# A change to a kernel

A Trainium2 kernel in raw Bass. Each change is traced through the code before it is run; then its result is given, and at the end why.

## The inputs

The reference program's inputs, by name, type and shape:

~~~text
L0_attn_x: float32 [4, 2048, 512]
L0_attn_ocr_context: float32 [4, 1024, 512]
L0_attn_Wq: float32 [512, 512]
L0_attn_bq: float32 [512]
L0_attn_Wk: float32 [512, 512]
L0_attn_bk: float32 [512]
L0_attn_Wv: float32 [512, 512]
L0_attn_bv: float32 [512]
L0_attn_Wo: float32 [512, 512]
L0_attn_bo: float32 [512]
L0_attn_ocr_bias: float32 [512]
L0_ffn_weight: float32 [512, 512]
L0_ffn_bias: float32 [512]
~~~

## The kernel

This version passes the check below. Parts that the changes do not touch are left out, as marked.

~~~python
import itertools
import math
from contextlib import ExitStack
import concourse.bass as bass
from concourse import mybir
F32 = mybir.dt.float32
F32R = mybir.dt.float32r
FP8 = mybir.dt.float8e4
ALU = mybir.AluOpType
ACT = mybir.ActivationFunctionType
AX = mybir.AxisListType
P = 128
D = 512
KB = D // P
B, S = 4, 2048
CH = 512
TT = CH // P
NCH = B * S // CH
QC = S // CH
HD = 32
HG = 4
NHG = D // (HG * HD)
NG = NHG * B
KT = S // P
SCALE = 1.0 / math.sqrt(HD)
BAND_R, BAND_V = 2, 0.1
EPS = 1e-5
FP6_MAX, QBLK, Q_EPS = 7.5, 32, 1e-30
NB = D // QBLK
GRID = 64.0
def at_least(eng, sem, value):
    if isinstance(value, int) and value <= 0:
        return
    eng.wait_ge(sem, value)
def f32(ap):
    return ap.bitcast(F32)
def build(nc, x, wq, wk, wv, wo, bq, bk, bv, bo, ocr_bias, ffn_w, ffn_b, out):
    x_ch = x.rearrange("(c t p) d -> c p t d", t=TT, p=P)
    out_ch = out.rearrange("(c t p) d -> c p t d", t=TT, p=P)
    def dram(name, shape):
        return nc.dram_tensor(name, shape, F32, kind="Internal").ap()
# ... lines 42 to 50 left out
    ctx = ExitStack()
    with ctx:
        def sem(name):
            return ctx.enter_context(nc.semaphore(name))
        ident = ctx.enter_context(nc.sbuf_tensor("ident", [P, P], F32))
        band_f = ctx.enter_context(nc.sbuf_tensor("band_f", [P, P + 2 * BAND_R], F32))
# ... lines 57 to 60 left out
def blocks(ap):
    return ap.rearrange("p t (b k) -> p t b k", k=QBLK)
# ... lines 63 to 73 left out
LN_STEPS = TT + 6
def project(nc, sem, ident, band_f, x_ch, wq, wk, wv, wo, bq, bk, bv, bo, ocr_bias, ffn_w,
# ... lines 76 to 88 left out
    NP = 3 * KB
    RING = 4
    ctx = ExitStack()
    with ctx:
        def sb(name, shape, dt=F32):
            return ctx.enter_context(nc.sbuf_tensor(name, shape, dt))
# ... lines 95 to 110 left out
        ps_t = ctx.enter_context(nc.psum_tensor("ps_t", [P, KB, CH], F32))
        ps_p = ctx.enter_context(nc.psum_tensor("ps_p", [P, RING, CH], F32))
        block = ctx.enter_context(nc.Block())
        @block.gpsimd
        def _(pool):
            nc.gpsimd.memset(ident[:], 0.0).then_inc(consts, 1)
            nc.gpsimd.memset(band_f[:], math.exp(BAND_V)).then_inc(consts, 1)
            nc.gpsimd.memset(eps[:], EPS).then_inc(consts, 1)
            pool.wait_ge(consts, 3)
            nc.gpsimd.affine_select(out=ident[:], in_=ident[:], compare_op=ALU.not_equal, fill=1.0, base=0,
                                    pattern=[[-1, P]], channel_multiplier=1).then_inc(consts, 1)
            nc.gpsimd.affine_select(out=band_f[:], in_=band_f[:], compare_op=ALU.is_ge, fill=1.0, base=0,
                                    pattern=[[1, P + 2 * BAND_R]], channel_multiplier=-1).then_inc(consts, 1)
            pool.wait_ge(consts, 5)
            nc.gpsimd.affine_select(out=band_f[:], in_=band_f[:], compare_op=ALU.is_ge, fill=1.0, base=2 * BAND_R,
                                    pattern=[[-1, P + 2 * BAND_R]], channel_multiplier=1).then_inc(consts, 1)
            def add_bias(c):
                pool.wait_ge(x_loaded, 16 * c + 16)
                at_least(pool, xb_out, 16 * c)
                nc.gpsimd.tensor_tensor(xb[:], xin[:], bo_row[:].unsqueeze(1).to_broadcast([P, TT, D]),
                                        ALU.add).then_inc(xb_ready, 1)
            pool.wait_ge(bo_loaded, 16)
            add_bias(0)
            add_bias(1)
            pool.wait_ge(wo_hi_done, 1)
            nc.gpsimd.tensor_tensor(wo_lo[:], wo_raw, f32(wo_hi[:]), ALU.subtract).then_inc(wo_split, 1)
            with pool.Fori(2, NCH) as c:
                add_bias(c)
        @block.sync
        def _(sp):
            sp.dma_start(xin[:], x_ch[0]).then_inc(x_loaded, 16)
            for n, w in enumerate((wq, wk, wv)):
                sp.dma_start(w_raw[:, n], w.rearrange("(k p) n -> p k n", p=P)).then_inc(w_loaded[n], 16)
                if n > 0:
                    continue
                for m, b in enumerate((bq, bk, ocr_bias)):
                    sp.dma_start(bias[:, m, :], b).then_inc(b_loaded, 16)
                sp.dma_start(bv_row[:], bv.partition_broadcast(P)).then_inc(b_loaded, 16)
                sp.dma_start(bo_row[:], bo.partition_broadcast(P)).then_inc(bo_loaded, 16)
            def store_xb(c):
                sp.wait_ge(xb_ready, c + 1)
                sp.dma_start(xb_d[c], xb[:]).then_inc(xb_out, 16)
            def load_x(c):
                store_xb(c - 1)
                sp.wait_ge(xhat_ready, TT * c)
                sp.dma_start(xin[:], x_ch[c]).then_inc(x_loaded, 16)
            def chunk(c, more, first=False):
                for n in range(2 * NHG):
                    if n == 0 and first:
                        sp.wait_ge(w_split, 1)
                        sp.dma_start(fw, ffn_w.rearrange("(t p) k -> p t k", p=P)).then_inc(fw_loaded, 16)
                    if n == 3 and first:
                        sp.wait_ge(w_split, 2)
                        sp.dma_start(wo_raw, wo.rearrange("(k p) n -> p k n", p=P)).then_inc(wo_loaded, 16)
                    if n == 2 * NHG - 2 and more:
                        load_x(c + 2)
                    hi_d, lo_d = (q_hi_d, q_lo_d) if n < NHG else (k_hi_d, k_lo_d)
                    sp.wait_ge(bank_free, RING + NP * c + n + 1)
                    sp.dma_start(hi_d[n % NHG * NCH + c], f32(s_hi[:, n % RING])).then_inc(part_out[n % RING], 16)
                    sp.dma_start(lo_d[n % NHG * NCH + c], f32(s_lo[:, n % RING])).then_inc(part_out[n % RING], 16)
                sp.wait_ge(bank_free, RING + NP * c + NP)
                for g in range(NHG):
                    sp.dma_start(v_d[g * NCH + c].rearrange("t p d -> p t d"),
                                 v_st[:, :, g * P:(g + 1) * P]).then_inc(v_out, 16)
                if first:
                    sp.wait_ge(wd_lo_done, KB)
                    sp.dma_start(wd_hi_d, f32(wd_hi[:])).then_inc(late_out, 16)
                    sp.dma_start(wd_lo_d, f32(wd_lo[:])).then_inc(late_out, 16)
                    sp.wait_ge(wo_split, 1)
                    sp.dma_start(wo_hi_d, f32(wo_hi[:])).then_inc(late_out, 16)
                    sp.dma_start(wo_lo_d, f32(wo_lo[:])).then_inc(late_out, 16)
            load_x(1)
            chunk(0, True, True)
            with sp.Fori(1, NCH - 2) as c:
                chunk(c, True)
            chunk(NCH - 2, False)
            store_xb(NCH - 1)
            chunk(NCH - 1, False)
            sp.wait_ge(late_out, 64)
            sp.wait_ge(xb_out, 16 * NCH)
            for s in part_out:
                sp.wait_ge(s, 64 * NCH)
            sp.wait_ge(v_out, 16 * NHG * NCH)
        @block.vector
        def _(v):
            v.sem_inc(bank_free, RING)
            def moments(c):
                v.wait_ge(x_loaded, 16 * c + 16)
                for t in range(TT):
                    nc.vector.bn_stats(stats[:, t, :], xin[:, t, :]).then_inc(ln_steps, 1)
                ln_variance(nc, v, ln_steps, LN_STEPS * c + TT, stats, mom)
# ... lines 202 to 209 left out
            def split_w(n):
                v.wait_ge(w_hi_done, n + 1)
                nc.vector.tensor_tensor(w_lo[:, n], w_raw[:, n], f32(w_hi[:, n]), ALU.subtract).then_inc(w_split, 1)
            def fw_scales():
                v.wait_ge(fw_loaded, 16)
                nc.vector.tensor_reduce(peak[:], blocks(fw), AX.X, ALU.max, apply_absolute_value=True).then_inc(fw_quant, 1)
                v.wait_ge(fw_quant, 1)
                nc.vector.tensor_scalar(qs[:], peak[:], GRID / FP6_MAX, GRID * Q_EPS, ALU.mult, ALU.max).then_inc(fw_quant, 1)
                v.wait_ge(fw_quant, 2)
                nc.vector.reciprocal(qr[:], qs[:]).then_inc(fw_quant, 1)
            def fw_round():
                v.wait_ge(fw_quant, 3)
                nc.vector.tensor_tensor(blocks(fw_q[:]), blocks(fw), qr[:].unsqueeze(3).to_broadcast([P, TT, NB, QBLK]),
                                        ALU.mult, saturate=False).then_inc(fw_quant, 1)
            def fw_scale_back():
                v.wait_ge(fw_quant, 4)
                nc.vector.tensor_tensor(blocks(fw_d[:]), blocks(fw_q[:]), qs[:].unsqueeze(3).to_broadcast([P, TT, NB, QBLK]),
                                        ALU.mult).then_inc(fw_quant, 1)
            def fw_parts():
                for k in range(KB):
                    v.wait_ge(wd_hi_done, k + 1)
                    nc.vector.tensor_tensor(wd_lo[:, k, :], ps_t[:, k, :], f32(wd_hi[:, k, :]),
                                            ALU.subtract).then_inc(wd_lo_done, 1)
            def chunk(c, more, split_w=lambda n: None, first=False):
# ... lines 234 to 238 left out
                for n in range(2 * NHG):
# ... lines 240 to 250 left out
                    nc.vector.scalar_tensor_tensor(
                        out=s_lo[:, n % RING], in0=ps_p[:, n % RING], scalar=bias[:, n // NHG, n % NHG:n % NHG + 1],
                        in1=f32(s_hi[:, n % RING]), op0=ALU.add, op1=ALU.subtract).then_inc(bank_free, 1)
                at_least(v, v_out, 16 * NHG * c)
                for t in range(TT):
                    if t == 0 and first:
# ... lines 257 to 269 left out
        @block.scalar
        def _(act):
            def std_of(c):
                act.wait_ge(ln_steps, LN_STEPS * c + LN_STEPS)
                nc.scalar.activation(std[:], mom[:, 3, :], ACT.Sqrt, bias=eps[:], scale=1.0 / D).then_inc(std_ready, 1)
            def split_w(n):
                act.wait_ge(w_loaded[n], 16)
                nc.scalar.activation(w_hi[:, n], w_raw[:, n], ACT.Copy).then_inc(w_hi_done, 1)
            def chunk(c, more, split_w=lambda n: None, first=False):
                split_w(0)
                for k in range(KB):
                    act.wait_ge(turned, KB * c + k + 1)
                    if k == 0:
                        at_least(act, proj_done, NP * c)
                    nc.scalar.activation(x_hi[:, k, :], ps_t[:, k, :], ACT.Copy).then_inc(xt_hi, 1)
                for n in range(2 * NHG):
                    if n in (1, 5):
                        split_w(n // 4 + 1)
                    if n == 3 and more:
                        std_of(c + 1)
                    act.wait_ge(proj_done, NP * c + n + 1)
                    at_least(act, part_out[n % RING], 64 * c + 32 * (n // RING))
                    nc.scalar.activation(s_hi[:, n % RING], ps_p[:, n % RING], ACT.Identity,
                                         bias=bias[:, n // NHG, n % NHG:n % NHG + 1]).then_inc(part_hi, 1)
                if first:
                    act.wait_ge(wo_loaded, 16)
                    nc.scalar.activation(wo_hi[:], wo_raw, ACT.Copy).then_inc(wo_hi_done, 1)
                    for k in range(KB):
                        act.wait_ge(wd_turned, k + 1)
                        nc.scalar.activation(wd_hi[:, k, :], ps_t[:, k, :], ACT.Copy).then_inc(wd_hi_done, 1)
            act.wait_ge(consts, 6)
            std_of(0)
            act.wait_ge(bias_ready, 1)
            chunk(0, True, split_w, True)
            with act.Fori(1, NCH - 1) as c:
                chunk(c, True)
            chunk(NCH - 1, False)
        @block.tensor
        def _(pe):
            def turn(c):
                pe.wait_ge(xhat_ready, TT * c + TT)
                if not isinstance(c, int):
                    pe.wait_ge(wd_lo_done, KB)
                for k in range(KB):
                    for t in range(TT):
                        last = nc.tensor.transpose(ps_t[:, k, t * P:(t + 1) * P], xhat[:, t, k * P:(k + 1) * P], ident[:])
                    last.then_inc(turned, 1)
            def turn_weights():
                pe.wait_ge(fw_quant, 5)
                for k in range(KB):
                    for t in range(TT):
                        last = nc.tensor.transpose(ps_t[:, k, t * P:(t + 1) * P], fw_d[:, t, k * P:(k + 1) * P], ident[:])
                    last.then_inc(wd_turned, 1)
            def products(c, n):
                if n % 4 == 0:
                    pe.wait_ge(w_split, n // 4 + 1)
                pe.wait_ge(bank_free, NP * c + n + 1)
                for k in range(KB):
                    if n == 0:
                        pe.wait_ge(xt_lo, KB * c + k + 1)
                    if n < 2 * NHG:
                        w, cols = n // NHG, slice(n % NHG * P, n % NHG * P + P)
                        terms = ((w_hi[:, w, k, cols], x_hi[:, k, :]), (w_hi[:, w, k, cols], x_lo[:, k, :]),
                                 (w_lo[:, w, k, cols], x_hi[:, k, :]))
                    else:
                        toks = slice(n % TT * P, n % TT * P + P)
                        terms = ((x_hi[:, k, toks], w_hi[:, 2, k, :]), (x_hi[:, k, toks], w_lo[:, 2, k, :]),
                                 (x_lo[:, k, toks], w_hi[:, 2, k, :]))
                    for j, (lhs, rhs) in enumerate(terms):
                        last = nc.tensor.matmul(ps_p[:, n % RING], lhs, rhs, start=(k == 0 and j == 0),
                                                stop=(k == KB - 1 and j == 2))
                last.then_inc(proj_done, 1)
            pe.wait_ge(consts, 6)
            turn(0)
            for n in range(NP):
                if n == 10:
                    turn_weights()
                products(0, n)
            with pe.Fori(1, NCH) as c:
                turn(c)
                for n in range(NP):
                    products(c, n)
def attend(nc, sem, ident, band_f, q_hi_d, q_lo_d, k_hi_d, k_lo_d, v_d, o_hi_d, o_lo_d, sum_d, rec_d):
    NU = NG * QC
    ST = NU * KT
    NM = ST // 2
    LEAD = 4
    ROWS = 3 * HD
    RING_S, RING_M = 3, 3
    MAXES = HG * TT * QC
    TURN_AFTER = 8
    SLOTS = 8
    PAIRS = KT // 2
    MERGES = PAIRS // 2 - 1
    SUM_AT = (4, 6)
    NDEN = HG * CH // P
    q_loaded = [sem(f"q_loaded{i}") for i in range(QC)]
    k_loaded = [sem(f"k_loaded{i}") for i in range(QC)]
    v_loaded = [sem(f"v_loaded{i}") for i in range(QC)]
    ones_set, max_scored, max_taken, max_row, shift_loaded = (
        sem("ones_set"), sem("max_scored"), sem("max_taken"), sem("max_row"), sem("shift_loaded"))
    scored, p_ready, banded, paired = sem("scored"), sem("p_ready"), sem("banded"), sem("paired")
    merged = [sem(f"merged{i}") for i in range(2)]
    pv_done, sum_done, o_copied, sum_copied, o_out, sum_out = (
        sem("pv_done"), sem("sum_done"), sem("o_copied"), sem("sum_copied"), sem("o_out"), sem("sum_out"))
    den_loaded, den_inverted, rec_out, rec_loaded = (
        sem("den_loaded"), sem("den_inverted"), sem("rec_out"), sem("rec_loaded"))
    o_scaled, o_hi_done, o_split = sem("o_scaled"), sem("o_hi_done"), sem("o_split")
    def near(s):
        u, kt = s // KT % QC, s % KT
        first, last = kt * P - BAND_R - u * CH, kt * P + P + BAND_R - u * CH
        a, b = max(first, 0), min(last, CH)
        return (a, b, a - first) if a < b else None
    bands_to = list(itertools.accumulate(int(near(s) is not None) for s in range(ST)))
    def max_seq(unit, j):
        return MAXES * unit + j + (unit - 1 + (j >= TURN_AFTER) if unit else 0)
    def turn_seq(unit):
        return MAXES * (unit + 1) + unit + (TURN_AFTER if unit < NU - 1 else 0)
    def max_at(s, m):
        at = HG * (s + KT + LEAD) + m
        return at // MAXES, at % MAXES
    def merges_to(m):
        return MERGES * (m // PAIRS) + m % PAIRS // 2
    ctx = ExitStack()
    with ctx:
        def sb(name, shape, dt=F32):
            return ctx.enter_context(nc.sbuf_tensor(name, shape, dt))
        q_st = sb("q_st", [P, QC, HG, CH], F32R)
        k_st = sb("k_st", [P, 2, QC, HG, CH], F32R)
        v_sb = sb("v_sb", [P, KT, P])
        p_sb = sb("p_sb", [P, SLOTS, HG, CH])
        acc = sb("acc", [P, 2, 2, HG, CH])
        ones = sb("ones", [P, HD])
        o_lo, o_hi = sb("o_lo", [P, CH], F32R), sb("o_hi", [P, CH], F32R)
        o_st, sum_st, rec_b = f32(o_lo[:]), f32(o_hi[:]), f32(o_hi[:])
        den, rec = sb("den", [P, NDEN]), sb("rec", [P, NDEN])
        part_max = sb("part_max", [P, 2, HG * TT, QC])
        neg_max = sb("neg_max", [P, HG * TT])
        shift = sb("shift", [HG * TT, P], F32R)
        ps_s = ctx.enter_context(nc.psum_tensor("ps_s", [P, RING_S, CH], F32))
        ps_m = ctx.enter_context(nc.psum_tensor("ps_m", [P, RING_M, CH], F32))
        ps_o = ctx.enter_context(nc.psum_tensor("ps_o", [P, CH], F32))
        ps_d = ctx.enter_context(nc.psum_tensor("ps_d", [P, CH], F32))
        block = ctx.enter_context(nc.Block())
        @block.sync
        def _(sp):
            def load_q(g, u):
                for r, part in enumerate((q_hi_d, q_hi_d, q_lo_d)):
                    sp.dma_start(f32(q_st[r * HD:(r + 1) * HD, u]),
                                 part[QC * g + u].rearrange("(h d) t -> d h t", d=HD)).then_inc(q_loaded[u], 16)
            def load_k(g, u):
                for r, part in enumerate((k_hi_d, k_lo_d, k_hi_d)):
                    sp.dma_start(f32(k_st[r * HD:(r + 1) * HD, g % 2, u]),
                                 part[QC * g + u].rearrange("(h d) t -> d h t", d=HD)).then_inc(k_loaded[u], 16)
            def load_v(g, u):
                sp.dma_start(v_sb[:, u * TT:(u + 1) * TT, :],
                             v_d[QC * g + u].rearrange("t p d -> p t d")).then_inc(v_loaded[u], 16)
            def put_shift(unit):
                sp.wait_ge(max_taken, turn_seq(unit) + 1)
                sp.dma_start(f32(q_st[ROWS:ROWS + 1, unit % QC]).rearrange("o h (t q) -> o (h t) q", q=P),
                             f32(shift[:])).then_inc(shift_loaded, 16)
            def spread(unit_d):
                return unit_d.rearrange("h t -> (h t)").rearrange("(p n) -> p n", n=NDEN)
            def store_o(unit):
                sp.wait_ge(o_split, unit + 1)
                sp.dma_start(o_hi_d[unit], f32(o_hi[:])).then_inc(o_out, 16)
                sp.dma_start(o_lo_d[unit], f32(o_lo[:])).then_inc(o_out, 16)
            def store_sum(unit):
                sp.wait_ge(sum_copied, unit + 1)
                sp.dma_start(sum_d[unit], sum_st[::HD, :]).then_inc(sum_out, 16)
            def load_den(unit):
                sp.wait_ge(sum_out, 16 * (unit + 1))
                sp.dma_start(den[:], spread(sum_d[unit])).then_inc(den_loaded, 16)
            def store_rec(unit):
                sp.wait_ge(den_inverted, unit + 1)
                sp.dma_start(spread(rec_d[unit]), rec[:]).then_inc(rec_out, 16)
            def load_rec(unit):
                sp.wait_ge(rec_out, 16 * (unit + 1))
                sp.dma_start(rec_b, rec_d[unit].unsqueeze(1).to_broadcast([HG, HD, CH])).then_inc(rec_loaded, 16)
            for u in range(QC):
                load_q(0, u)
                load_k(0, u)
            for u in range(QC):
                load_v(0, u)
            put_shift(0)
            for unit in range(NU + 1):
                g, u = unit // QC, unit % QC
                for kt in range(KT):
                    s = KT * unit + kt
                    if unit > 0:
                        if kt == 7:
                            store_sum(unit - 1)
                        if kt == 8:
                            load_den(unit - 1)
                        if kt == 10:
                            store_rec(unit - 1)
                        if kt == 11:
                            load_rec(unit - 1)
                    if unit == NU:
                        continue
                    if 0 < g and u == 0 and kt == 3:
                        sp.wait_ge(pv_done, KT * unit)
                        load_v(g, QC - 1)
                    if g + 1 < NG:
                        if kt == 1 and u > 0:
                            sp.wait_ge(scored, HG * (s - 1))
                            load_q(g + 1, u - 1)
                        if kt in (5, 8) and u < 2:
                            sp.wait_ge(scored, HG * KT * QC * g)
                            load_k(g + 1, 2 * u + (kt == 8))
                        if u == QC - 1 and kt in (7, 11, 15):
                            n = (kt - 7) // 4
                            sp.wait_ge(pv_done, KT * unit + TT * (n + 1))
                            load_v(g + 1, n)
                    if 0 < g and u == 0 and kt == 1:
                        sp.wait_ge(scored, HG * (s - 1))
                        load_q(g, QC - 1)
                    if kt == KT - 2 and unit + 1 < NU:
                        put_shift(unit + 1)
                    if kt == KT - 1 and unit > 0:
                        store_o(unit - 1)
            store_o(NU - 1)
            sp.wait_ge(o_out, 32 * NU)
            sp.wait_ge(sum_out, 16 * NU)
            sp.wait_ge(rec_out, 16 * NU)
        @block.tensor
        def _(pe):
            def maximum(unit, j):
                g, u = unit // QC, unit % QC
                n, h, t = j // (HG * TT), j // TT % HG, j % TT
                if j == 0:
                    pe.wait_ge(q_loaded[u], 48 * (g + 1))
                if u == 0 and j % (HG * TT) == 0:
                    pe.wait_ge(k_loaded[n], 48 * (g + 1))
                seq = max_seq(unit, j)
                at_least(pe, max_taken, seq - RING_M + 1)
                nc.tensor.matmul(ps_m[:, seq % RING_M, :], q_st[0:ROWS, u, h, t * P:(t + 1) * P],
                                 k_st[0:ROWS, g % 2, n, h, :], start=True, stop=True).then_inc(max_scored, 1)
            def turn(unit):
                seq = turn_seq(unit)
                pe.wait_ge(max_taken, seq - RING_M + 1)
                pe.wait_ge(max_row, unit + 1)
                nc.tensor.transpose(ps_m[0:HG * TT, seq % RING_M, 0:P], neg_max[:], ident[:]).then_inc(max_scored, 1)
            def ahead(unit, j):
                if unit < NU:
                    maximum(unit, j)
                if j == TURN_AFTER - 1 and unit <= NU:
                    turn(unit - 1)
            def score(s, h):
                unit, kt = s // KT, s % KT
                if h == 0 and kt == 0:
                    pe.wait_ge(shift_loaded, 16 * (unit + 1))
                at_least(pe, p_ready, HG * s + h - RING_S + 1)
                nc.tensor.matmul(ps_s[:, (HG * s + h) % RING_S, :],
                                 k_st[0:ROWS + 1, unit // QC % 2, kt // TT, h, kt % TT * P:(kt % TT + 1) * P],
                                 q_st[0:ROWS + 1, unit % QC, h, :], start=True, stop=True).then_inc(scored, 1)
            def weigh(s):
                unit, kt = s // KT, s % KT
                if kt == 0:
                    at_least(pe, o_copied, unit)
                if unit % QC == 0 and kt % TT == 0:
                    pe.wait_ge(v_loaded[kt // TT], 16 * (unit // QC + 1))
                pe.wait_ge(p_ready, HG * (s + 1))
                if near(s):
                    pe.wait_ge(banded, bands_to[s])
                for h in range(HG):
                    last = nc.tensor.matmul(ps_o[h * HD:(h + 1) * HD, :], v_sb[:, kt, h * HD:(h + 1) * HD],
                                            p_sb[:, s % SLOTS, h, :], start=(kt == 0), stop=(kt == KT - 1))
                last.then_inc(pv_done, 1)
            def add_keys(unit, n):
                if n == 0:
                    at_least(pe, sum_copied, unit)
                pe.wait_ge(merged[n], 16 * MERGES * (unit + 1))
                for h in range(HG):
                    last = nc.tensor.matmul(ps_d[h * HD:(h + 1) * HD, :], ones[:], acc[:, unit % 2, n, h, :],
                                            start=(n == 0), stop=(n == 1))
                last.then_inc(sum_done, 1)
            pe.wait_ge(ones_set, 3)
            for j in range(MAXES):
                maximum(0, j)
            for j in range(HG * LEAD):
                ahead(1, j)
            for s in range(ST + SUM_AT[1] + 1):
                if s < ST:
                    for h in range(HG):
                        score(s, h)
                        ahead(*max_at(s, h))
                if 2 <= s < ST + 2:
                    weigh(s - 2)
                if s >= KT and s % KT in SUM_AT:
                    add_keys(s // KT - 1, SUM_AT.index(s % KT))
        @block.scalar
        def _(act):
            def copy_o(unit):
                act.wait_ge(pv_done, KT * (unit + 1))
                at_least(act, o_out, 32 * unit)
                nc.scalar.activation(o_st, ps_o[:], ACT.Copy).then_inc(o_copied, 1)
            def copy_sum(unit):
                act.wait_ge(sum_done, 2 * (unit + 1))
                at_least(act, o_out, 32 * unit)
                nc.scalar.activation(sum_st, ps_d[:], ACT.Copy).then_inc(sum_copied, 1)
            def o_high(unit):
                act.wait_ge(o_scaled, unit + 1)
                nc.scalar.activation(o_hi[:], o_st, ACT.Copy).then_inc(o_hi_done, 1)
            for s in range(ST):
                unit, kt = s // KT, s % KT
                if kt == 2 and unit > 0:
                    copy_o(unit - 1)
                if kt == 7 and unit > 0:
                    copy_sum(unit - 1)
                if kt == 13 and unit > 0:
                    o_high(unit - 1)
                if s >= SLOTS:
                    old = (s - SLOTS) // 2
                    act.wait_ge(pv_done, s - SLOTS + 1)
                    act.wait_ge(paired, old + 1)
                    if s % 2 == 0 and old % PAIRS > 1:
                        act.wait_ge(merged[old % 2], 16 * merges_to(old))
                for h in range(HG):
                    act.wait_ge(scored, HG * s + h + 1)
                    nc.scalar.activation(p_sb[:, s % SLOTS, h, :], ps_s[:, (HG * s + h) % RING_S, :], ACT.Exp,
                                         scale=SCALE).then_inc(p_ready, 1)
            copy_o(NU - 1)
            copy_sum(NU - 1)
            o_high(NU - 1)
        @block.vector
        def _(v):
            def take(unit, j):
                seq = max_seq(unit, j)
                n, col = j // (HG * TT), j % (HG * TT)
                v.wait_ge(max_scored, seq + 1)
                nc.vector.tensor_reduce(part_max[:, unit % 2, col, n:n + 1], ps_m[:, seq % RING_M, :], AX.X,
                                        ALU.max).then_inc(max_taken, 1)
            def rows(unit):
                v.wait_ge(max_taken, max_seq(unit, MAXES - 1) + 1)
                nc.vector.tensor_reduce(neg_max[:], part_max[:, unit % 2], AX.X, ALU.max, negate=True).then_inc(max_row, 1)
            def turn(unit):
                v.wait_ge(max_scored, turn_seq(unit) + 1)
                at_least(v, shift_loaded, 16 * unit)
                nc.vector.tensor_copy(shift[:], ps_m[0:HG * TT, turn_seq(unit) % RING_M, 0:P]).then_inc(max_taken, 1)
            def ahead(unit, j):
                if unit < NU:
                    take(unit, j)
                if j == 0 and unit <= NU:
                    rows(unit - 1)
                if j == TURN_AFTER - 1 and unit <= NU:
                    turn(unit - 1)
            def spread_band(s):
                if not near(s):
                    return
                q0, q1, f0 = near(s)
                v.wait_ge(p_ready, HG * (s + 1))
                view = p_sb[:, s % SLOTS, :, q0:q1]
                factor = band_f[:, f0:f0 + q1 - q0].unsqueeze(1).to_broadcast([P, HG, q1 - q0])
                nc.vector.tensor_tensor(view, view, factor, ALU.mult).then_inc(banded, 1)
            def invert(unit):
                v.wait_ge(den_loaded, 16 * (unit + 1))
                at_least(v, rec_out, 16 * unit)
                nc.vector.reciprocal(rec[:], den[:]).then_inc(den_inverted, 1)
            nc.vector.memset(ones[:], 1.0).then_inc(ones_set, 1)
            for j in range(MAXES):
                take(0, j)
            for j in range(HG * LEAD):
                ahead(1, j)
            for m in range(NM):
                if m > 0:
                    spread_band(2 * m - 1)
                for s in (2 * m, 2 * m + 1):
                    for h in range(HG):
                        ahead(*max_at(s, h))
                spread_band(2 * m)
                if m % PAIRS == 4 and m > PAIRS:
                    invert(m // PAIRS - 1)
            spread_band(2 * NM - 1)
            invert(NU - 1)
        @block.gpsimd
        def _(pool):
            def scale_o(unit):
                pool.wait_ge(o_copied, unit + 1)
                pool.wait_ge(rec_loaded, 16 * (unit + 1))
                nc.gpsimd.tensor_tensor(o_st, o_st, rec_b, ALU.mult).then_inc(o_scaled, 1)
            def o_low(unit):
                pool.wait_ge(o_hi_done, unit + 1)
                nc.gpsimd.tensor_tensor(o_lo[:], o_st, f32(o_hi[:]), ALU.subtract).then_inc(o_split, 1)
            for i in range(2):
                nc.gpsimd.memset(f32(k_st[ROWS:ROWS + 1, i]), 1.0).then_inc(ones_set, 1)
            for m in range(NM):
                s = 2 * m
                pool.wait_ge(p_ready, HG * (s + 2))
                if near(s) or near(s + 1):
                    pool.wait_ge(banded, bands_to[s + 1])
                unit, n = m // PAIRS, m % PAIRS
                p_even, p_odd, total = p_sb[:, s % SLOTS], p_sb[:, (s + 1) % SLOTS], acc[:, unit % 2, n % 2]
                if n < 2:
                    at_least(pool, sum_done, 2 * (unit - 2) + n + 1)
                    nc.gpsimd.tensor_tensor(total, p_even, p_odd, ALU.add).then_inc(paired, 1)
                else:
                    pool.wait_ge(pv_done, s + 1)
                    nc.gpsimd.tensor_tensor(p_even, p_even, p_odd, ALU.add).then_inc(paired, 1)
                    at_least(pool, merged[n % 2], 16 * (merges_to(m) - 1))
                    pool.wait_ge(paired, m + 1)
                    pool.dma_start(total, p_even, accum_op=ALU.add).then_inc(merged[n % 2], 16)
                if n == 4 and unit > 0:
                    scale_o(unit - 1)
                if n == 5 and unit > 0:
                    o_low(unit - 1)
            scale_o(NU - 1)
            o_low(NU - 1)
def finish(nc, sem, ident, ffn_b, xb_d, wo_hi_d, wo_lo_d, wd_hi_d, wd_lo_d, o_hi_d, o_lo_d, out_ch):
    wo_in, wd_in, o_in, xb_in, fb_in = (
        [sem(f"wo_in{i}") for i in range(2)], sem("wd_in"), [sem(f"o_in{i}") for i in range(2)],
        [sem(f"xb_in{i}") for i in range(2)], sem("fb_in"))
    fb_split, fb_ready, consts2 = sem("fb_split"), sem("fb_ready"), sem("consts2")
    out_projected, x1_ready, ln2_steps, std2_ready, rstd2_ready = (
# ... lines 684 to 688 left out
    QS = TT + 3
    ctx = ExitStack()
    with ctx:
        def sb(name, shape, dt=F32):
            return ctx.enter_context(nc.sbuf_tensor(name, shape, dt))
        wo_hi, wo_lo = sb("wo_hi2", [P, KB, D], F32R), sb("wo_lo2", [P, KB, D], F32R)
        wd_hi, wd_lo = sb("wd_hi2", [P, KB, D], F32R), sb("wd_lo2", [P, KB, D], F32R)
        o_hi, o_lo = sb("o_hi2", [P, 2, NHG, CH], F32R), sb("o_lo2", [P, 2, NHG, CH], F32R)
        xb, x1 = sb("xb2", [P, 2, TT, D]), sb("x1", [P, 2, TT, D])
        y, y_q, xd = sb("y", [P, TT, D]), sb("y_q", [P, TT, D], FP8), sb("xd", [P, TT, D])
        t_hi, t_lo = sb("t_hi", [P, KB, CH], F32R), sb("t_lo", [P, KB, CH], F32R)
        res = sb("res", [P, 2, TT, D])
        fb_raw, fb_low = sb("fb_raw", [1, D]), sb("fb_low", [1, D], F32R)
# ... lines 702 to 706 left out
        ps_t = ctx.enter_context(nc.psum_tensor("ps_t2", [P, KB, CH], F32))
        ps_r = ctx.enter_context(nc.psum_tensor("ps_r", [P, TT, CH], F32))
        block = ctx.enter_context(nc.Block())
        @block.sync
        def _(sp):
            def o_by_chunk(part_d, c):
                return part_d.rearrange("(g c) p t -> c p g t", g=NHG)[c]
            def load_o(c):
                at_least(sp, out_projected, TT * (c - 1))
                sp.dma_start(f32(o_hi[:, c % 2]), o_by_chunk(o_hi_d, c)).then_inc(o_in[c % 2], 16)
                sp.dma_start(f32(o_lo[:, c % 2]), o_by_chunk(o_lo_d, c)).then_inc(o_in[c % 2], 16)
            def load_xb(c):
                at_least(sp, x1_ready, TT * (c - 1))
                sp.dma_start(xb[:, c % 2], xb_d[c]).then_inc(xb_in[c % 2], 16)
            def store(c):
                sp.wait_ge(res_ready, TT * c + TT)
                sp.dma_start(out_ch[c], res[:, c % 2]).then_inc(out_done[c % 2], 16)
            sp.dma_start(f32(wo_hi[:]), wo_hi_d).then_inc(wo_in[0], 16)
            load_o(0)
            sp.dma_start(f32(wo_lo[:]), wo_lo_d).then_inc(wo_in[1], 16)
            load_xb(0)
            sp.dma_start(fb_raw[:], ffn_b.unsqueeze(0)).then_inc(fb_in, 16)
            load_o(1)
            sp.dma_start(f32(wd_hi[:]), wd_hi_d).then_inc(wd_in, 16)
            sp.dma_start(f32(wd_lo[:]), wd_lo_d).then_inc(wd_in, 16)
            load_xb(1)
            sp.wait_ge(fb_split, 2)
            sp.dma_start(f32(fb[1:2, :]), f32(fb_low[:])).then_inc(fb_ready, 16)
            for c in range(2, NCH + 2):
                if c < NCH:
                    load_o(c)
                    load_xb(c)
                store(c - 2)
            for i in range(2):
                sp.wait_ge(out_done[i], 16 * (NCH // 2))
        @block.gpsimd
        def _(pool):
            nc.gpsimd.memset(eps2[:], EPS).then_inc(consts2, 1)
            nc.gpsimd.memset(f32(ones2[:]), 1.0).then_inc(consts2, 1)
        @block.scalar
        def _(act):
            def high(c):
                for k in range(KB):
                    act.wait_ge(turned2, KB * c + k + 1)
                    if k == 0:
                        at_least(act, ffn_done, TT * c)
                    nc.scalar.activation(t_hi[:, k, :], ps_t[:, k, :], ACT.Copy).then_inc(t_hi_done, 1)
            def normalise(c):
                act.wait_ge(ln2_steps, LN_STEPS * c + LN_STEPS)
                nc.scalar.activation(std[:], mom[:, 3, :], ACT.Sqrt, bias=eps2[:], scale=1.0 / D).then_inc(std2_ready, 1)
                act.wait_ge(rstd2_ready, 2 * c + 2)
                at_least(act, quant, QS * c)
                for t in range(TT):
                    nc.scalar.activation(y[:, t, :], x1[:, c % 2, t, :], ACT.Identity, bias=nmr[:, t:t + 1],
                                         scale=rstd[:, t:t + 1]).then_inc(y_ready, 1)
            act.wait_ge(consts2, 2)
            act.wait_ge(fb_in, 16)
            nc.scalar.activation(fb[0:1, :], fb_raw[:], ACT.Copy).then_inc(fb_split, 1)
            normalise(0)
            for c in range(NCH):
                high(c)
                if c + 1 < NCH:
                    normalise(c + 1)
        @block.vector
        def _(v):
            def quantise(c, between):
                b3 = [P, TT, NB, QBLK]
                for t in range(TT):
                    v.wait_ge(y_ready, TT * c + t + 1)
                    nc.vector.tensor_reduce(peak[:, t, :], y[:, t, :].rearrange("p (b k) -> p b k", k=QBLK), AX.X,
                                            ALU.max, apply_absolute_value=True).then_inc(quant, 1)
                between(0)
                v.wait_ge(quant, QS * c + TT)
                nc.vector.tensor_scalar(qs[:], peak[:], GRID / FP6_MAX, GRID * Q_EPS, ALU.mult, ALU.max).then_inc(quant, 1)
                v.wait_ge(quant, QS * c + TT + 1)
                nc.vector.reciprocal(qr[:], qs[:]).then_inc(quant, 1)
# ... lines 783 to 786 left out
                v.wait_ge(quant, QS * c + TT + 3)
                at_least(v, turned2, KB * c)
                nc.vector.tensor_tensor(blocks(xd[:]), blocks(y_q[:]), qs[:].unsqueeze(3).to_broadcast(b3),
                                        ALU.mult).then_inc(xd_ready, 1)
                between(2)
            def low(c):
                for k in range(KB):
                    v.wait_ge(t_hi_done, KB * c + k + 1)
                    nc.vector.tensor_tensor(t_lo[:, k, :], ps_t[:, k, :], f32(t_hi[:, k, :]),
                                            ALU.subtract).then_inc(t_lo_done, 1)
# ... lines 797 to 804 left out
            def norm_factors(c):
                ln_variance(nc, v, ln2_steps, LN_STEPS * c + TT, stats, mom)
                v.wait_ge(std2_ready, c + 1)
                nc.vector.reciprocal(rstd[:], std[:]).then_inc(rstd2_ready, 1)
                v.wait_ge(rstd2_ready, 2 * c + 1)
                nc.vector.scalar_tensor_tensor(out=nmr[:], in0=mom[:, 0, :], scalar=-1.0, in1=rstd[:],
                                               op0=ALU.mult, op1=ALU.mult).then_inc(rstd2_ready, 1)
            def last_sum(c, t):
                if t == 0:
                    at_least(v, out_done[c % 2], 16 * (c // 2))
                v.wait_ge(ffn_done, TT * c + t + 1)
                nc.vector.tensor_tensor(res[:, c % 2, t, :], ps_r[:, t, :], x1[:, c % 2, t, :], ALU.add).then_inc(res_ready, 1)
# ... lines 817 to 833 left out
        def _(pe):
            def out_project(c, tiles):
                for t in tiles:
                    if t == 0:
                        pe.wait_ge(o_in[c % 2], 32 * (c // 2 + 1))
                    if c == 1:
                        pe.wait_ge(x1_ready, t + 1)
                    if c > 1:
                        pe.wait_ge(res_ready, TT * (c - 2) + t + 1)
                    for k in range(NHG):
                        toks = slice(t * P, (t + 1) * P)
                        terms = ((o_hi[:, c % 2, k, toks], wo_hi[:, k, :]), (o_lo[:, c % 2, k, toks], wo_hi[:, k, :]),
                                 (o_hi[:, c % 2, k, toks], wo_lo[:, k, :]))
                        for j, (lhs, rhs) in enumerate(terms):
                            if c == 0 and t == 0 and k == 0 and j != 1:
                                pe.wait_ge(wo_in[j // 2], 16)
                            last = nc.tensor.matmul(ps_r[:, t, :], lhs, rhs, start=(k == 0 and j == 0),
                                                    stop=(k == NHG - 1 and j == 2))
                    last.then_inc(out_projected, 1)
            def turn(c):
                pe.wait_ge(xd_ready, c + 1)
                at_least(pe, t_lo_done, KB * c)
                for k in range(KB):
                    for t in range(TT):
                        last = nc.tensor.transpose(ps_t[:, k, t * P:(t + 1) * P], xd[:, t, k * P:(k + 1) * P], ident[:])
                    last.then_inc(turned2, 1)
            def linear(c):
                for t in range(TT):
                    if c + 1 < NCH:
                        pe.wait_ge(x1_ready, TT * (c + 1) + t + 1)
                    else:
                        pe.wait_ge(x1_ready, TT * c + t + 1)
                        pe.wait_ge(res_ready, TT * (c - 1) + t + 1)
                    nc.tensor.matmul(ps_r[:, t, :], ones2[:], fb[:], start=True, stop=False)
                    for k in range(KB):
                        if t == 0:
                            pe.wait_ge(t_lo_done, KB * c + k + 1)
                        toks = slice(t * P, (t + 1) * P)
                        terms = ((t_hi[:, k, toks], wd_hi[:, k, :]), (t_hi[:, k, toks], wd_lo[:, k, :]),
                                 (t_lo[:, k, toks], wd_hi[:, k, :]))
                        for j, (lhs, rhs) in enumerate(terms):
                            last = nc.tensor.matmul(ps_r[:, t, :], lhs, rhs, start=False,
                                                    stop=(k == KB - 1 and j == 2))
                    last.then_inc(ffn_done, 1)
            out_project(0, range(TT))
            for c in range(NCH):
                if c + 1 < NCH:
                    out_project(c + 1, (0, 1))
                turn(c)
                if c + 1 < NCH:
                    out_project(c + 1, (2, 3))
                if c == 0:
                    pe.wait_ge(consts2, 2)
                    pe.wait_ge(fb_ready, 16)
                    pe.wait_ge(wd_in, 32)
                linear(c)
def kernel(L0_attn_x, L0_attn_ocr_context, L0_attn_Wq, L0_attn_bq, L0_attn_Wk, L0_attn_bk, L0_attn_Wv,
# ... lines 891 to 905 left out
    aps = {n: nc.dram_tensor(f"in_{n}", a.shape, mybir.dt.from_np(a.dtype), kind="ExternalInput").ap()
           for n, a in layout.items()}
    out = nc.dram_tensor("out_y", (B * S, D), F32, kind="ExternalOutput").ap()
# ... lines 909 to 912 left out
~~~

## The check

Each version is built for the chip and then run in the instruction-level simulator with its race detector on. The run must end, and the outputs must be finite and agree with the reference within bounds. A version can fail by a data race, a semaphore race, a deadlock, NaN or inf, wrong values, a read of memory that it has not written, or a refusal by the build. The simulator fills memory that was never written with NaN and refuses most reads of bytes that still belong to an earlier tile. The race detector takes semaphore waits and drains, with what follows from them, as order. Queue order serves between TensorE's matmuls and transposes, except in the row-tile case below; on another engine it does not order a compute instruction's write after an earlier compute instruction's read, whatever the distance. It also counts as data races, when nothing orders them, two engines on one PSUM bank and 32-partition quadrant, reads included; two matmuls from different row tiles of one tiling mode into one bank and quadrant; and two Pool instructions in which different Q7 cores both read or both write the same 16 partitions, the cores being counted from each operand's start partition. A wait on an engine's compute instruction covers its earlier compute instructions. Most reads of SBUF or PSUM bytes last written under another tensor's name are refused, padding included.

## Change 1, to the kernel above

~~~diff
--- before.py
+++ after.py
@@ -355,13 +355,14 @@
     NM = ST // 2
     LEAD = 4
     ROWS = 3 * HD
-    RING_S, RING_M = 3, 3
+    RING_S, RING_M = 3, 4
     MAXES = HG * TT * QC
     TURN_AFTER = 8
     SLOTS = 8
     PAIRS = KT // 2
     MERGES = PAIRS // 2 - 1
-    SUM_AT = (4, 6)
+    SUM_AT = 7
+    SUM_AFTER = HG * (SUM_AT + LEAD + 1)
     NDEN = HG * CH // P
     q_loaded = [sem(f"q_loaded{i}") for i in range(QC)]
     k_loaded = [sem(f"k_loaded{i}") for i in range(QC)]
@@ -381,10 +382,20 @@
         a, b = max(first, 0), min(last, CH)
         return (a, b, a - first) if a < b else None
     bands_to = list(itertools.accumulate(int(near(s) is not None) for s in range(ST)))
-    def max_seq(unit, j):
+    def max_no(unit, j):
         return MAXES * unit + j + (unit - 1 + (j >= TURN_AFTER) if unit else 0)
-    def turn_seq(unit):
+    def turn_no(unit):
         return MAXES * (unit + 1) + unit + (TURN_AFTER if unit < NU - 1 else 0)
+    def sums_before(unit, j):
+        return max(unit - 2 + (j >= SUM_AFTER), 0)
+    def max_place(unit, j):
+        return max_no(unit, j) + sums_before(unit, j)
+    def turn_place(unit):
+        return turn_no(unit) + (sums_before(unit + 1, TURN_AFTER) if unit < NU - 1 else NU - 2)
+    def sum_place(unit):
+        return max_place(unit + 2, SUM_AFTER) - 1 if unit < NU - 2 else MAXES * NU + NU + unit
+    sum_places = {sum_place(unit): unit for unit in range(NU)}
+    sums_to = list(itertools.accumulate(int(place in sum_places) for place in range(sum_place(NU - 1) + 1)))
     def max_at(s, m):
         at = HG * (s + KT + LEAD) + m
         return at // MAXES, at % MAXES
@@ -409,7 +420,6 @@
         ps_s = ctx.enter_context(nc.psum_tensor("ps_s", [P, RING_S, CH], F32))
         ps_m = ctx.enter_context(nc.psum_tensor("ps_m", [P, RING_M, CH], F32))
         ps_o = ctx.enter_context(nc.psum_tensor("ps_o", [P, CH], F32))
-        ps_d = ctx.enter_context(nc.psum_tensor("ps_d", [P, CH], F32))
         block = ctx.enter_context(nc.Block())
         @block.sync
         def _(sp):
@@ -425,7 +435,7 @@
                 sp.dma_start(v_sb[:, u * TT:(u + 1) * TT, :],
                              v_d[QC * g + u].rearrange("t p d -> p t d")).then_inc(v_loaded[u], 16)
             def put_shift(unit):
-                sp.wait_ge(max_taken, turn_seq(unit) + 1)
+                sp.wait_ge(max_taken, turn_no(unit) + 1)
                 sp.dma_start(f32(q_st[ROWS:ROWS + 1, unit % QC]).rearrange("o h (t q) -> o (h t) q", q=P),
                              f32(shift[:])).then_inc(shift_loaded, 16)
             def spread(unit_d):
@@ -457,13 +467,13 @@
                 for kt in range(KT):
                     s = KT * unit + kt
                     if unit > 0:
-                        if kt == 7:
+                        if kt == 8:
                             store_sum(unit - 1)
-                        if kt == 8:
+                        if kt == 9:
                             load_den(unit - 1)
-                        if kt == 10:
+                        if kt == 11:
                             store_rec(unit - 1)
-                        if kt == 11:
+                        if kt == 12:
                             load_rec(unit - 1)
                     if unit == NU:
                         continue
@@ -494,6 +504,13 @@
             sp.wait_ge(rec_out, 16 * NU)
         @block.tensor
         def _(pe):
+            def free_bank(place):
+                old = place - RING_M
+                if old in sum_places:
+                    pe.wait_ge(sum_copied, sum_places[old] + 1)
+                else:
+                    at_least(pe, max_taken, old + 1 - sums_to[max(old, 0)])
+                return place % RING_M
             def maximum(unit, j):
                 g, u = unit // QC, unit % QC
                 n, h, t = j // (HG * TT), j // TT % HG, j % TT
@@ -501,15 +518,13 @@
                     pe.wait_ge(q_loaded[u], 48 * (g + 1))
                 if u == 0 and j % (HG * TT) == 0:
                     pe.wait_ge(k_loaded[n], 48 * (g + 1))
-                seq = max_seq(unit, j)
-                at_least(pe, max_taken, seq - RING_M + 1)
-                nc.tensor.matmul(ps_m[:, seq % RING_M, :], q_st[0:ROWS, u, h, t * P:(t + 1) * P],
+                bank = free_bank(max_place(unit, j))
+                nc.tensor.matmul(ps_m[:, bank, :], q_st[0:ROWS, u, h, t * P:(t + 1) * P],
                                  k_st[0:ROWS, g % 2, n, h, :], start=True, stop=True).then_inc(max_scored, 1)
             def turn(unit):
-                seq = turn_seq(unit)
-                pe.wait_ge(max_taken, seq - RING_M + 1)
+                bank = free_bank(turn_place(unit))
                 pe.wait_ge(max_row, unit + 1)
-                nc.tensor.transpose(ps_m[0:HG * TT, seq % RING_M, 0:P], neg_max[:], ident[:]).then_inc(max_scored, 1)
+                nc.tensor.transpose(ps_m[0:HG * TT, bank, 0:P], neg_max[:], ident[:]).then_inc(max_scored, 1)
             def ahead(unit, j):
                 if unit < NU:
                     maximum(unit, j)
@@ -536,28 +551,31 @@
                     last = nc.tensor.matmul(ps_o[h * HD:(h + 1) * HD, :], v_sb[:, kt, h * HD:(h + 1) * HD],
                                             p_sb[:, s % SLOTS, h, :], start=(kt == 0), stop=(kt == KT - 1))
                 last.then_inc(pv_done, 1)
-            def add_keys(unit, n):
-                if n == 0:
-                    at_least(pe, sum_copied, unit)
-                pe.wait_ge(merged[n], 16 * MERGES * (unit + 1))
-                for h in range(HG):
-                    last = nc.tensor.matmul(ps_d[h * HD:(h + 1) * HD, :], ones[:], acc[:, unit % 2, n, h, :],
-                                            start=(n == 0), stop=(n == 1))
+            def add_keys(unit):
+                bank = free_bank(sum_place(unit))
+                for n in range(2):
+                    pe.wait_ge(merged[n], 16 * MERGES * (unit + 1))
+                    for h in range(HG):
+                        last = nc.tensor.matmul(ps_m[h * HD:(h + 1) * HD, bank, :], ones[:], acc[:, unit % 2, n, h, :],
+                                                start=(n == 0), stop=(n == 1))
                 last.then_inc(sum_done, 1)
             pe.wait_ge(ones_set, 3)
             for j in range(MAXES):
                 maximum(0, j)
             for j in range(HG * LEAD):
                 ahead(1, j)
-            for s in range(ST + SUM_AT[1] + 1):
+            for s in range(ST + SUM_AT + 1):
                 if s < ST:
                     for h in range(HG):
                         score(s, h)
                         ahead(*max_at(s, h))
-                if 2 <= s < ST + 2:
-                    weigh(s - 2)
-                if s >= KT and s % KT in SUM_AT:
-                    add_keys(s // KT - 1, SUM_AT.index(s % KT))
+                if s % 2 == 1 and s < ST + 2:
+                    if s > 2:
+                        weigh(s - 2)
+                    if s < ST:
+                        weigh(s - 1)
+                if s >= KT and s % KT == SUM_AT:
+                    add_keys(s // KT - 1)
         @block.scalar
         def _(act):
             def copy_o(unit):
@@ -565,9 +583,9 @@
                 at_least(act, o_out, 32 * unit)
                 nc.scalar.activation(o_st, ps_o[:], ACT.Copy).then_inc(o_copied, 1)
             def copy_sum(unit):
-                act.wait_ge(sum_done, 2 * (unit + 1))
+                act.wait_ge(sum_done, unit + 1)
                 at_least(act, o_out, 32 * unit)
-                nc.scalar.activation(sum_st, ps_d[:], ACT.Copy).then_inc(sum_copied, 1)
+                nc.scalar.activation(sum_st, ps_m[:, sum_place(unit) % RING_M, :], ACT.Copy).then_inc(sum_copied, 1)
             def o_high(unit):
                 act.wait_ge(o_scaled, unit + 1)
                 nc.scalar.activation(o_hi[:], o_st, ACT.Copy).then_inc(o_hi_done, 1)
@@ -575,9 +593,9 @@
                 unit, kt = s // KT, s % KT
                 if kt == 2 and unit > 0:
                     copy_o(unit - 1)
-                if kt == 7 and unit > 0:
+                if kt == 8 and unit > 0:
                     copy_sum(unit - 1)
-                if kt == 13 and unit > 0:
+                if kt == 14 and unit > 0:
                     o_high(unit - 1)
                 if s >= SLOTS:
                     old = (s - SLOTS) // 2
@@ -595,18 +613,17 @@
         @block.vector
         def _(v):
             def take(unit, j):
-                seq = max_seq(unit, j)
                 n, col = j // (HG * TT), j % (HG * TT)
-                v.wait_ge(max_scored, seq + 1)
-                nc.vector.tensor_reduce(part_max[:, unit % 2, col, n:n + 1], ps_m[:, seq % RING_M, :], AX.X,
+                v.wait_ge(max_scored, max_no(unit, j) + 1)
+                nc.vector.tensor_reduce(part_max[:, unit % 2, col, n:n + 1], ps_m[:, max_place(unit, j) % RING_M, :], AX.X,
                                         ALU.max).then_inc(max_taken, 1)
             def rows(unit):
-                v.wait_ge(max_taken, max_seq(unit, MAXES - 1) + 1)
+                v.wait_ge(max_taken, max_no(unit, MAXES - 1) + 1)
                 nc.vector.tensor_reduce(neg_max[:], part_max[:, unit % 2], AX.X, ALU.max, negate=True).then_inc(max_row, 1)
             def turn(unit):
-                v.wait_ge(max_scored, turn_seq(unit) + 1)
+                v.wait_ge(max_scored, turn_no(unit) + 1)
                 at_least(v, shift_loaded, 16 * unit)
-                nc.vector.tensor_copy(shift[:], ps_m[0:HG * TT, turn_seq(unit) % RING_M, 0:P]).then_inc(max_taken, 1)
+                nc.vector.tensor_copy(shift[:], ps_m[0:HG * TT, turn_place(unit) % RING_M, 0:P]).then_inc(max_taken, 1)
             def ahead(unit, j):
                 if unit < NU:
                     take(unit, j)
@@ -632,13 +649,12 @@
             for j in range(HG * LEAD):
                 ahead(1, j)
             for m in range(NM):
-                if m > 0:
-                    spread_band(2 * m - 1)
                 for s in (2 * m, 2 * m + 1):
                     for h in range(HG):
                         ahead(*max_at(s, h))
-                spread_band(2 * m)
-                if m % PAIRS == 4 and m > PAIRS:
+                        if h == 1 and s > 0:
+                            spread_band(s - 1)
+                if m % PAIRS == 5 and m > PAIRS:
                     invert(m // PAIRS - 1)
             spread_band(2 * NM - 1)
             invert(NU - 1)
@@ -669,9 +685,9 @@
                     at_least(pool, merged[n % 2], 16 * (merges_to(m) - 1))
                     pool.wait_ge(paired, m + 1)
                     pool.dma_start(total, p_even, accum_op=ALU.add).then_inc(merged[n % 2], 16)
-                if n == 4 and unit > 0:
+                if n == 5 and unit > 0:
                     scale_o(unit - 1)
-                if n == 5 and unit > 0:
+                if n == 6 and unit > 0:
                     o_low(unit - 1)
             scale_o(NU - 1)
             o_low(NU - 1)
~~~

### Trace

1. The diff in order.
 - Constants: `RING_M` 3→4, `SUM_AT` becomes 7, and `SUM_AFTER = HG * (SUM_AT + LEAD + 1)` is added.
 - Numbering: `max_no`/`turn_no` count semaphore steps, `max_place`/`turn_place`/`sum_place` count slots of the `ps_m` ring, and `sum_places`/`sums_to` are tables.
 - `ps_d` is removed, so row sums go into a `ps_m` bank.
 - Sync: `put_shift` is renumbered, and the sum, den and rec DMAs move one kt later.
 - Tensor: `free_bank` is new. `maximum` and `turn` use it. `add_keys` handles both halves in one call with one `sum_done` increment. `weigh` runs in pairs at odd s.
 - Scalar: `copy_sum` waits `sum_done` at `unit + 1`, reads `ps_m`, and moves to kt 8. `o_high` moves to kt 14.
 - Vector: takes are renumbered, `spread_band(s - 1)` sits after h == 1, and `invert` moves to m % 8 == 5.
 - Pool: `scale_o` moves to n == 5 and `o_low` to n == 6.

2. Bank count. `ps_s` has 3 banks, `ps_m` 4, `ps_o` 1: 8 banks of 2 KiB, exactly the eight per partition. It fits.

3. Is the place numbering contiguous with PE order? MAXES = 4·4·4 = 64, KT = 16, SUM_AFTER = 4·12 = 48. `add_keys(0)` runs at s = 23, after `ahead(*max_at(23, 3))`: 4·(23+20)+3 = 175, which is unit 2, j = 47. `max_no(2, 47)` = 128+47+1+1 = 177, with no sums before. `max_place(2, 48)` = 178+1 = 179, so `sum_place(0)` = 178, bank 2. Places 177, 178, 179 follow the issue order.

4. Does each reuse of a bank wait for its last reader? For the sum at 178, old = 174 and the wait is `max_taken` ≥ 175 − 0, the take of step 174. For place 182 (unit 2, j = 51, s = 24, h = 3), old = 178 is in `sum_places`, so the wait is `sum_copied` ≥ 1. For place 183, old = 179 and the wait is 180 − 1 = 179, which is step 178, the right one. Takes use `max_no` for `max_scored`, which sums do not increment. No bank of `ps_m` is met by two engines at once here.

5. Can the wait at place 182 block for ever? `copy_sum(0)` runs on Scalar at s = 24 before its exps and needs `sum_done` ≥ 1, given at s = 23. Also, `score(24, 3)`, earlier on PE, needs `p_ready` ≥ 97, an exp that follows `copy_sum`. So the copy is already past. This closes.

6. Sum operands. `ps_m[h*HD:(h+1)*HD, bank, :]` places each head in its own quadrant, with start at n == 0 and stop at n == 1, and no other matmul sits between. `start` clears only that bank and quadrant, as the Trainium skill's PSUM page states. The contents of `acc` are covered by `merged[n]` ≥ 48·(unit+1).

7. Paired `weigh`. At s = 17 PE weighs 15, then 16. `weigh(16)` needs `o_copied` ≥ 1. Scalar's `copy_o(0)` comes at s = 18 and needs `pv_done` ≥ 16, given by `weigh(15)`. Scalar reaches s = 18 once the exps of s = 17 are done, whose scores precede on PE. `weigh(s-1)` waits `p_ready` ≥ HG·s and `banded`. Vector's `spread_band(s - 1)` follows the takes h = 0, 1 of s, which PE issues before weighing at s. The takes h = 2, 3 come after it, and the 4-slot ring lets PE run ahead. No cycle is seen.

8. Later chain of unit 1. `store_sum(0)` at kt 8 follows `sum_copied`. `load_den` is at kt 9, `invert(0)` at m = 13, `store_rec` at kt 11, `load_rec` at kt 12, `scale_o(0)` at Pool m = 13 and `o_high(0)` at Scalar s = 30. `o_low(0)` at Pool m = 14 then lets `store_o(0)` run at kt 15, before `copy_o(1)` at s = 34 waits `o_out` ≥ 32. While Pool waits at m = 13, Scalar at s = 30 needs only `paired` ≥ 12. This closes.

9. Which waits on `sum_done` remain? Its producer changed from two increments per unit to one: the old `add_keys(unit, n)` incremented per n, and the new one increments once after both n. Scalar's consumer was rescaled to `unit + 1`. The other consumer is Pool: `at_least(pool, sum_done, 2 * (unit - 2) + n + 1)`. This line is in no hunk. The last hunk starts at `at_least(pool, merged[n % 2], ...)`, and the offsets agree (649 + 12 against 632 + 13 gives +16, and 669 → 685 is +16), so nothing between was altered. Does the old scale still work?

10. Run by hand.
 - Units 0 and 1: targets are at most 0 (unit 1, n = 1 gives 2·(−1)+2 = 0), so they are skipped.
 - Unit 2, m = 16: target 1, met by `add_keys(0)` at s = 23. m = 17: target 2, met by `add_keys(1)` at PE s = 39. Pool holds at m = 17 until then. Scalar needs `paired` ≥ 18 only at s = 42 ((42−8)//2 = 17), so PE reaches s = 39. Late, but it passes, and the order for `acc` is stricter than needed.
 - Unit 3, m = 24: target 3, met by `add_keys(2)` at s = 55. Scalar needs `paired` ≥ 25 at s = 56, so this just passes.
 - Unit 3, m = 25 (n = 1): target 2·1+1+1 = 4, the fourth increment, from `add_keys(3)` at s = 71.

11. Can PE reach s = 71 with Pool held before the add of m = 25? `paired` stands at 25. Scalar at s = 58 has old = (58−8)//2 = 25 and runs `act.wait_ge(paired, old + 1)`, that is ≥ 26. Only Pool's m = 25 gives the 26th, so Scalar stops before the exps of s = 58 with `p_ready` = 4·58 = 232. On PE, `score(58, 3)` waits for 4·58+3−3+1 = 233. PE stops in s = 58, thirteen steps short of `add_keys(3)`.

12. Could anything else raise `sum_done`? Its only printed increment is `last.then_inc(sum_done, 1)` in `add_keys`. Pool waits on PE, PE on Scalar, Scalar on Pool: a closed cycle that timing cannot break. NU = 16·4 = 64, so unit 3 is always reached.

13. Weighing. The ring sharing and the pairing of `weigh` held in the trips traced. The lines left out in `build`, `chunk`, `ln_variance`, `normalise`, `quantise`, `residual` and `kernel` do not touch this semaphore as printed. No race was found before unit 3. The stall in step 11 is certain on every schedule, so the forecast is that the run stops with Pool, Scalar and PE waiting on each other at unit 3.

Verdict before the run: it deadlocks (chance of passing: 2 in 100).

### Result

The version deadlocked.

~~~text
DeadlockException: Deadlock detected!
simulate(): machine quiescent with 46 timeline(s) still parked — deadlock:
  core 0 I-1267: parked on SemWait { wait: SyncWait { sync_type: semaphore, id: 166, ant_name: Some("den_inverted"), wait_mode: sem_ge_imm, wait_value: Some(3), wait_reg: None }, receive_overhead_ns: 0 }
  core 0 I-26310: parked on SemWait { wait: SyncWait { sync_type: semaphore, id: 156, ant_name: Some("paired"), wait_mode: sem_ge_imm, wait_value: Some(26), wait_reg: None }, receive_overhead_ns: 4 }
  core 0 I-37512: parked on SemWait { wait: SyncWait { sync_type: semaphore, id: 149, ant_name: Some("max_scored"), wait_mode: sem_ge_imm, wait_value: Some(320), wait_reg: None }, receive_overhead_ns: 7 }
  core 0 I-4105: parked on SemWait { wait: SyncWait { sync_type: semaphore, id: 154, ant_name: Some("p_ready"), wait_mode: sem_ge_imm, wait_value: Some(233), wait_reg: None }, receive_overhead_ns: 29 }
[cut]
~~~

## Trying a fix

Steps 9 to 12 found this. In the message, `paired` 26 is Scalar at s = 58 and `p_ready` 233 is `score(58, 3)`; `max_scored` 320 is `take(4, 59)`. Pool's line is cut. Pool must wait for `sum_done` at `unit - 1` for either n.

~~~diff
--- before.py
+++ after.py
@@ -678,5 +678,5 @@
                 p_even, p_odd, total = p_sb[:, s % SLOTS], p_sb[:, (s + 1) % SLOTS], acc[:, unit % 2, n % 2]
                 if n < 2:
-                    at_least(pool, sum_done, 2 * (unit - 2) + n + 1)
+                    at_least(pool, sum_done, unit - 1)
                     nc.gpsimd.tensor_tensor(total, p_even, p_odd, ALU.add).then_inc(paired, 1)
                 else:
~~~

`add_keys(unit - 2)` raises `sum_done` to `unit - 1` after reading both halves of `acc[:, unit % 2]`, at s = 16 * unit - 9, before the scores of the unit that Pool then sums. So the overwrite stays ordered and the cycle opens. No space or semaphore is added. The remaining risk is a fault first met after unit 3, at a group change or in the last sums; the place numbers there agree by hand. Chance of passing: 90 in 100.

The patched version passed the check.

The pass confirms that Pool's one rescaled wait removes the stall, and that ring sharing, paired `weigh` and the last sums hold in the simulator; the patched version was not run on a chip. It cures the fault and keeps all of the change. For n = 0 it waits for both halves' reads, as the single increment already implies. By the code, incrementing `sum_done` after each n, with `copy_sum` back at `2 * (unit + 1)` and Pool's old line kept, would also do; this was not run.

## Why change 1 failed

A wait for a count holds only for the number of increments that its producer makes per unit. The rule comes from the code. Before the change, one increment for each n made Pool's line right: it let Pool overwrite a half of `acc` only after PE had read it. The repaired wait keeps that protection. A chip would hang too (not run): the Trainium skill's hang guide lists unsatisfiable semaphore waits as a usual cause.

The trace in hindsight. The forecast was right, and steps 9 to 11 decided it.

Step 8 is false where "Scalar at s = 30 needs only `paired` ≥ 12": `o_high(0)` there first waits `o_scaled` ≥ 1, which Pool gives only in `scale_o(0)` at m = 13, and the code also waits `pv_done` ≥ 23 and, with s even and old = 11, `merged[1]` ≥ 64. The fourth DMA on that semaphore is issued at m = 11, before Pool's m = 13, and the chain up to `scale_o(0)` needs nothing of Scalar past s = 29, so the step's closing stands.

Step 13 speaks for left-out lines, but `sum_done` is created and used inside `attend`, which is printed whole. The patched version keeps the ring sharing and paired `weigh`, which settles those doubts for the simulator.

To carry over. When a change alters how many times a semaphore is incremented per unit, find every wait on that semaphore, on every engine and outside the diff's hunks, and recompute its target as a function of the unit. Check it beyond the first unit where it is positive: here unit 2 still passed and unit 3 did not.
